# A change to a kernel

A Trainium2 kernel in raw Bass. Each change is traced through the code before it is run; then its result is given, and at the end why.

## The inputs

From the reference program:

~~~python
kernel_name = 'mk_adj_resnorm_d4_adj_r2_917f06'
~~~

The reference program's inputs, by name, type and shape:

~~~text
x: float32 [2048, 64]
adj: float32 [2048, 2048]
L0_gnn_W: float32 [128, 64]
L0_gnn_b: float32 [64]
L1_gnn_t: float32 [1]
L1_gnn_B: float32 [64, 64]
L1_gnn_W1: float32 [65, 128]
L1_gnn_b1: float32 [128]
L1_gnn_W2: float32 [128, 64]
L1_gnn_b2: float32 [64]
L2_gnn_weight: float32 [64, 64]
L2_gnn_bias: float32 [64]
L3_gnn_kernel: float32 [64, 64]
L3_gnn_bias: float32 [64]
~~~

## The kernel

This version passes the check below. Parts that the changes do not touch are left out, as marked.

~~~python
from contextlib import ExitStack
import numpy as np
import concourse.bass as bass
from concourse import mybir
ALU = mybir.AluOpType
ACT = mybir.ActivationFunctionType
AX_X = mybir.AxisListType.X
F32 = mybir.dt.float32
F16 = mybir.dt.float16
BF16 = mybir.dt.bfloat16
I32 = mybir.dt.int32
I16 = mybir.dt.int16
U16 = mybir.dt.uint16
RMAX = bass.bass_isa.ReduceOp.max
P = 128
QD = 32
NQ = P // QD
CW = 512
NEIGHBOURS = 100
LN_EPS = 1e-5
CENTRED = ("b1", "W2", "BT", "WL2", "b2", "b3", "K")
WCOLS = {"WA": 64, "b0": 64, "WB": 64, "W1": 128, **{name: 64 for name in CENTRED}, "I": 64,
         "w1t": 1, "h_bias": 1, "t": 1}
NBLOCKS = 16
CCOLS = {"ident": P, "paired": P, "own": QD, "base": NBLOCKS * QD, "spread": P, "count": NQ * QD, "each": 1}
def column_ranges(widths):
    at, out = 0, {}
    for name, w in widths.items():
        out[name] = (at, at + w)
        at += w
    return out, at
def gnn_kernel(nc, x, adj, wpack, cpack, out):
    N, D = x.shape
    NB = N // P
    NE = N // CW
    NR = NB // NE
    QROWS = N // NQ
    SLOTS = 4
    ALL_SLOTS = 2 * SLOTS
    WR, WTOT = column_ranges(WCOLS)
    CR, CTOT = column_ranges(CCOLS)
    PART_SCALE = [None, 4096.0, 4096.0, 16384.0]
    SUM_SCALE = [None, 1 / 4096.0, 2.0 ** (127 - NEIGHBOURS) / 4096.0, 1 / 16384.0]
    with ExitStack() as ctx:
        def sb(name, shape, dt):
            return ctx.enter_context(nc.sbuf_tensor(name, shape, dt))
        def psum(name, shape, dt):
            return ctx.enter_context(nc.psum_tensor(name, shape, dt))
        def sem(name):
            return ctx.enter_context(nc.semaphore(name))
        stage = sb("stage", [P, SLOTS, NQ, QROWS], F32)
        AT = sb("AT", [P, NB, NE, CW], BF16)
        WT = sb("WT", [P, NE, NB, CW], I16)
        XP = sb("XP", [P, 2, NB, 2 * D], F16)
        X = sb("X", [P, NB, D], F32)
        Z = sb("Z", [P, NB, D], F32)
        XB = sb("XB", [P, NB, D], F32)
        weights = sb("weights", [P, WTOT], F32)
        cb = sb("cb", [P, CTOT], BF16)
        diag = sb("diag", [P, NB, P], F16)
        cnt = sb("cnt", [P, NR, NQ, QD], BF16)
        later = sb("later", [P, 2, CW], BF16)
        sum0 = sb("sum0", [P, 2, CW], F32)
        t = sb("t", [P, NB, D], F32)
        v = sb("v", [P, NB, D + 1], F32)
# ... lines 66 to 86 left out
        inv = sb("inv", [P, NB], F32)
        xs = sb("xs", [P, 8], F32)
        xt0 = diag[:].rearrange("p c n -> p (c n)").bitcast(F32).rearrange("p (k n) -> p k n", k=2)
        sumL, xtL, hid = stage[:, 0], stage[:, 2], stage[:, 3]
        ZP = Z[:].rearrange("p c f -> p (c f)").bitcast(F16).rearrange("p (c f) -> p c f", c=NB)
        psC = psum("psC", [P, NQ, CW], F32)
        psS = psum("psS", [P, CW], F32)
        psN = psum("psN", [P, CW], F32)
        psX = psum("psX", [P, CW], F32)
        psH = psum("psH", [P, CW], F32)
# ... lines 97 to 99 left out
        weights_loaded = sem("weights_loaded")
        filled = [sem(f"filled{i}") for i in range(ALL_SLOTS)]
        transposed = sem("transposed")
        h_bias_ready = sem("h_bias_ready")
        xmax_ready = sem("xmax_ready")
        xmax_all = sem("xmax_all")
        scale_ready = sem("scale_ready")
        inverse_ready = sem("inverse_ready")
# ... lines 108 to 114 left out
        spread_taken = sem("spread_taken")
# ... lines 116 to 122 left out
        deg_taken = sem("deg_taken")
# ... lines 124 to 129 left out
        sum_taken = sem("sum_taken")
        xt_ready = sem("xt_ready")
        xt_taken = sem("xt_taken")
        hid_ready = sem("hid_ready")
        hid_taken = sem("hid_taken")
        z_ready = sem("z_ready")
        z_taken = sem("z_taken")
        dz_ready = sem("dz_ready")
        dense_ready = sem("dense_ready")
        dense_taken = sem("dense_taken")
# ... lines 140 to 159 left out
        def W(name, upto=None):
            return weights[:, WR[name][0]:WR[upto or name][1]]
        def C(name):
            return cb[:, CR[name][0]:CR[name][1]]
        def chunk(e, n=1):
            return slice(NR * e, NR * (e + n))
        def layer_chunk(l, e):
            return NE * l + e
        def parts_count(l, e):
            return 1 if l == 0 else 2 + layer_chunk(l - 1, e)
        def per_node(row):
            return row.unsqueeze(2).to_broadcast([P, row.shape[1], D])
        def per_feature(row, n=NR):
            return row.unsqueeze(1).to_broadcast([P, n, D])
        def natural(cols):
            return cols.rearrange("p (k b h) -> p k h b", b=QD, h=2)
        def sum_bank(l, e):
            if l == 0:
                return psS[:]
            return (psN[:], psS[:])[e % 2] if l == 1 else (psN[:], psC[:, 2], psC[:, 3], psS[:])[e]
        def z_bank(e):
            return (psN[:], psS[:])[e % 2]
        def deg_bank(e):
            return psH if e == 0 else psX
        def dense_bank(l, e):
            if l == 0:
                return psH[:]
            return (psH[:], psH[:], psX[:], psH[:])[e] if l == 1 else (psH[:], psX[:], psC[:, 0], psC[:, 1])[e]
        def turn_bank(e):
            return psC[:, e % 2]
        PAIRS = NQ // 2
        STEPS = NE * NR
        def slot_of(m):
            return m if m < 8 else m - 8 if m < 12 else m - 6 if m < 14 else m - 14
        def fills_before(m):
            return sum(slot_of(k) == slot_of(m) for k in range(m))
        def slot(s):
            if s < SLOTS:
                return stage[:, s]
            flat = WT[:, s // 2].rearrange("p k n -> p (k n)").bitcast(F32)
            return flat[:, (s % 2) * N:(s % 2 + 1) * N].rearrange("p (Q j) -> p Q j", Q=NQ)
# ... lines 201 to 203 left out
        def store(queue, h, q):
            cs = chunk(2 * h, 2)
            queue.dma_start(od[q][:, cs], X[QD * q:QD * (q + 1), cs]).then_inc(stored, 16)
# ... lines 207 to 209 left out
            def load_lower(m):
                if m >= ALL_SLOTS:
                    sp.wait_ge(transposed, m - 8 + 1 if m < 12 else m - 6 + 1)
                for q in range(NQ // 2):
                    sp.dma_start(slot(slot_of(m))[QD * q:QD * (q + 1)], ad[m, q]
                                 ).then_inc(filled[slot_of(m)], 16)
# ... lines 216 to 234 left out
        def _(pool):
            steps = [0]
            def step(ins):
                steps[0] += 1
                ins.then_inc(pool_step, 1)
                pool.wait_ge(pool_step, steps[0])
            def square_relu(e):
                pool.wait_ge(y_ready, e + 1)
                ye = v[:, chunk(e), 0:D]
                nc.gpsimd.tensor_tensor(X[:, chunk(e)], ye, ye, ALU.mult).then_inc(ysq_ready, 1)
            def centre_relu(e):
                pool.wait_ge(ymean_ready, e + 1)
                ye = v[:, chunk(e), 0:D]
                step(nc.gpsimd.tensor_tensor(ye, ye, per_node(ymean[:, chunk(e)]), ALU.add))
            def combine(e):
                te = t[:, chunk(e)]
                pool.wait_ge(ssroot_ready, e + 1)
                step(nc.gpsimd.tensor_tensor(te, v[:, chunk(e), 0:D], per_node(ssroot[:, chunk(e)]), ALU.mult))
                step(nc.gpsimd.tensor_tensor(te, te, XB[:, chunk(e)], ALU.add))
                nc.gpsimd.tensor_tensor(X[:, chunk(e)], te, te, ALU.mult).then_inc(tsq_ready, 1)
            def scale_rows(e):
                pool.wait_ge(root_ready, e + 1)
                nc.gpsimd.tensor_tensor(X[:, chunk(e)], t[:, chunk(e)], per_node(root[:, e, 0]), ALU.mult
                                        ).then_inc(x_ready, 1)
            def add_bias(e):
                pool.wait_ge(z_taken, e + 1)
                nc.gpsimd.tensor_tensor(Z[:, chunk(e)], Z[:, chunk(e)], per_feature(W("b0")), ALU.add
                                        ).then_inc(z_biased, 1)
            def weigh(e):
                pool.wait_ge(deg_taken, e + 1)
                pool.wait_ge(z_biased, e + 1)
                nc.gpsimd.tensor_tensor(Z[:, chunk(e)], Z[:, chunk(e)], per_node(degp[:, chunk(e)]),
                                        ALU.mult).then_inc(dz_ready, 1)
            def l2_root(e):
                pool.wait_ge(ss_ready, e + 1)
                nc.gpsimd.tensor_tensor(ssroot[:, chunk(e)], ss[:, chunk(e)], power[:, 0, 0:NR],
                                        ALU.pow).then_inc(ssroot_ready, 1)
            def var_root(l, e):
                pool.wait_ge(var_ready, layer_chunk(l, e) + 1)
                n = 2 if l == 2 else 1
                nc.gpsimd.tensor_tensor(root[:, e, 0:n], var[:, e, 0:n], power[:, 0:n, 0:NR],
                                        ALU.pow).then_inc(root_ready, 1)
            def diagonals(e):
                pool.wait_ge(deg_taken, e + 1)
                nc.gpsimd.tensor_tensor(diag[:, chunk(e)], C("paired").unsqueeze(1).to_broadcast([P, NR, P]),
                                        ndeg[:, chunk(e)].unsqueeze(2).to_broadcast([P, NR, P]), ALU.mult
                                        ).then_inc(diag_ready, 1)
            def residual(l, e):
                pool.wait_ge(x_ready, layer_chunk(l - 1, e) + 1)
                if l == 1 and e == 0:
                    pool.wait_ge(centred, 1)
                nc.gpsimd.tensor_tensor(XB[:, chunk(e)], X[:, chunk(e)], per_feature(W(f"b{l}")),
                                        ALU.add).then_inc(xb_ready, 1)
            def norm_root(h):
                pool.wait_ge(n2_ready, h + 1)
                cs = chunk(2 * h, 2)
                nc.gpsimd.tensor_tensor(nroot[:, cs], n2[:, cs], power[:, 1, 0:2 * NR], ALU.pow
                                        ).then_inc(nroot_ready, 1)
            nc.gpsimd.memset(power[:, 0], -0.5)
            nc.gpsimd.memset(v[:, :, D:D + 1], LN_EPS)
            nc.gpsimd.memset(power[:, 1], 0.5).then_inc(power_ready, 1)
            pool.wait_ge(power_ready, 1)
            pool.wait_ge(xmax_ready, 1)
            nc.gpsimd.partition_all_reduce(xs[:, 1:2], xs[:, 0:1], P, RMAX).then_inc(xmax_all, 1)
            pool.wait_ge(xmean_ready, 1)
            nc.gpsimd.tensor_tensor(XB[:], X[:], per_node(xmean[:]), ALU.add).then_inc(xc_ready, 1)
            pool.wait_ge(own_weights_loaded, 16)
            add_bias(0)
            weigh(0)
            for e in range(1, NE):
                add_bias(e)
            pool.wait_ge(xc_ready, 1)
            pool.wait_ge(consts_loaded, 16)
            for e in range(NE - 2):
                square_relu(e)
                centre_relu(e)
                l2_root(e)
                combine(e)
                var_root(0, e)
                scale_rows(e)
                weigh(e + 1)
                diagonals(e)
                residual(1, e)
            diagonals(2)
# ... lines 319 to 323 left out
            var_root(0, 3)
            pool.wait_ge(parts_ready, parts_count(1, 3))
            residual(1, 2)
            residual(1, 3)
# ... lines 328 to 339 left out
        def _(act):
            def load_upper(m):
                if m >= ALL_SLOTS:
                    act.wait_ge(transposed, m - 8 + 1 if m < 12 else m - 6 + 1)
                for q in range(NQ // 2, NQ):
                    act.dma_start(slot(slot_of(m))[QD * q:QD * (q + 1)], ad[m, q]
                                  ).then_inc(filled[slot_of(m)], 16)
            def split_high():
                act.wait_ge(inverse_ready, 1)
                nc.scalar.activation(XP[:, 0, :, 0:D], X[:], ACT.Copy, scale=xs[:, 4:5]).then_inc(high_ready, 1)
            def take_z(e):
                act.wait_ge(z_ready, e + 1)
                nc.scalar.activation(Z[:, chunk(e)], z_bank(e)[:, 0:NR * D].rearrange("p (r f) -> p r f", r=NR),
                                     ACT.Copy).then_inc(z_taken, 1)
            def take_xt(l, e):
                act.wait_ge(xt_ready, NE * l + e + 1)
                if l == 0 and e == 0:
                    act.wait_ge(scale_ready, 1)
                if l == 0 and e >= 2:
                    act.wait_ge(z_ready, e - 1)
                to = xt0[:, e % 2] if l == 0 else xtL[:, e]
                scale = xs[:, 3:4] if l == 0 else SUM_SCALE[1]
                nc.scalar.activation(to, psX[:], ACT.Copy, scale=scale).then_inc(xt_taken, 1)
            def take_counts(e):
                act.wait_ge(counts_ready, e + 1)
                nc.scalar.activation(cnt[:].rearrange("p r (k h) b -> p (r k) h b", h=2), natural(psH[:]),
                                     ACT.Copy).then_inc(counts_taken, 1)
            def take_spread(e):
                act.wait_ge(spread_ready, e + 1)
                nc.scalar.activation(natural(later[:, e % 2]), psH[:].rearrange("p (k h b) -> p k h b", h=2, b=QD),
                                     ACT.Copy).then_inc(spread_taken, 1)
            def take_sum(l, e):
                i = layer_chunk(l, e)
                act.wait_ge(sum_ready, i + 1)
                if l == 0 and e >= 2:
                    act.wait_ge(dense_ready, i - 1)
                to = sum0[:, e % 2] if l == 0 else sumL[:, e]
                scale = xs[:, 3:4] if l == 0 else SUM_SCALE[l]
                nc.scalar.activation(to.rearrange("p (k h b) -> p k h b", h=2, b=QD), natural(sum_bank(l, e)),
                                     ACT.Copy, scale=scale).then_inc(sum_taken, 1)
            def take_chain(i, h):
                act.wait_ge(chain_ready, PAIRS * i + h + 1)
                e, m = i // NR, i % NR
                tiles = slice(NQ * m + PAIRS * h, NQ * m + PAIRS * (h + 1))
                nc.scalar.activation(WT[:, e, tiles], psC[:, PAIRS * h:PAIRS * (h + 1)], ACT.Relu
                                     ).then_inc(chain_taken, 1)
            def take_step(i):
                for h in range(PAIRS):
                    take_chain(i, h)
            def take_turned(e):
                act.wait_ge(turned, e + 1)
                nc.scalar.activation(XP[:, 0, chunk(e)], turn_bank(e).rearrange("p (Q f) -> p Q f", Q=NQ),
                                     ACT.Copy).then_inc(turned_taken, 1)
            def take_hidden(e):
                act.wait_ge(hid_ready, e + 1)
                if e == 0:
                    act.wait_ge(h_bias_ready, 1)
                nc.scalar.activation(hid[:, e], psX[:], ACT.Tanh, bias=W("h_bias")).then_inc(hid_taken, 1)
            def squares(l, e):
                act.wait_ge(dense_taken, layer_chunk(l, e) + 1)
                nc.scalar.activation(v[:, chunk(e), 0:D], t[:, chunk(e)], ACT.Square, scale=0.125
                                     ).then_inc(square_ready, 1)
            def norm_tanh(e):
                act.wait_ge(norm_ready, e + 1)
                nc.scalar.activation(tanh[:, chunk(e)], norm[:, chunk(e)], ACT.Tanh).then_inc(tanh_ready, 1)
            def norm_squares(e):
                act.wait_ge(dense_ready, layer_chunk(3, e) + 1)
                rows = dense_bank(3, e).rearrange("p (r f) -> p r f", r=NR)[:, :, D:2 * D]
                nc.scalar.activation(v[:, chunk(e), 0:D], rows, ACT.Square).then_inc(sq_ready, 1)
# ... lines 409 to 415 left out
            def take_logs(h):
                act.wait_ge(atanh_in, h + 1)
                cs = chunk(2 * h, 2)
                nc.scalar.activation(logs[:, 0, cs], norm[:, cs], ACT.Ln, bias=1.0, scale=1.0)
                nc.scalar.activation(logs[:, 1, cs], norm[:, cs], ACT.Ln, bias=1.0, scale=-1.0).then_inc(ln_ready, 1)
            load_upper(0)
            for q in range(NQ // 2, NQ):
# ... lines 423 to 428 left out
            take_xt(0, 0)
            load_upper(6)
            load_upper(7)
            take_counts(0)
            take_xt(0, 1)
            load_upper(8)
            take_spread(0)
            take_sum(0, 0)
            take_z(0)
            take_step(0)
            load_upper(9)
            take_xt(0, 2)
            take_z(1)
            load_upper(10)
            take_step(1)
            take_xt(0, 3)
            load_upper(11)
            take_z(2)
            take_z(3)
            take_counts(1)
            load_upper(12)
            take_step(2)
            load_upper(13)
            take_spread(1)
            take_step(3)
            load_upper(14)
            take_sum(0, 1)
            take_step(4)
            load_upper(15)
            take_step(5)
            take_counts(2)
            take_step(6)
            take_spread(2)
            take_step(7)
            take_sum(0, 2)
            take_step(8)
            take_xt(1, 0)
            take_step(9)
            take_hidden(0)
            take_counts(3)
            take_sum(0, 3)
            take_spread(3)
            take_step(10)
            take_xt(1, 1)
            take_step(11)
            take_hidden(1)
            take_step(12)
            take_xt(1, 2)
            take_step(13)
            take_hidden(2)
            take_step(14)
            take_sum(1, 0)
            take_xt(1, 3)
            take_sum(1, 1)
            take_hidden(3)
            take_step(15)
            squares(1, 0)
            take_sum(1, 2)
            squares(1, 1)
# ... lines 488 to 528 left out
        def _(dve):
            steps = [0]
            def step(ins):
                steps[0] += 1
                ins.then_inc(dve_step, 1)
                dve.wait_ge(dve_step, steps[0])
            def transposes(m):
                e, r = m // NR, m % NR
                dve.wait_ge(filled[slot_of(m)], 16 * NQ * (fills_before(m) + 1))
                halves = slot(slot_of(m)).rearrange("p Q j -> p (Q j)").bitcast(BF16).rearrange(
                    "p (k h c a w) -> p k h c a w", k=2, h=2, a=QD, w=2)
                to = AT[:, :, e, P * r:P * (r + 1)].rearrange("p c (k b h) -> p k c b h", k=2, h=2)
                nc.vector.transpose(to[:, :, :, :, 0], halves[:, :, 0, :, :, 1])
                nc.vector.transpose(to[:, :, :, :, 1], halves[:, :, 1, :, :, 1]).then_inc(transposed, 1)
            def split(l, e, rows, scale):
                parts = ZP[:, chunk(e)] if l == 2 else XP[:, l % 2, chunk(e)]
                step(nc.vector.tensor_scalar(parts[:, :, 0:D], rows, scale, None, ALU.mult))
                nc.vector.scalar_tensor_tensor(parts[:, :, D:2 * D], rows, scale, parts[:, :, 0:D],
                                               ALU.mult, ALU.subtract).then_inc(parts_ready, 1)
            def take_degrees(e):
                cs = chunk(e)
                dve.wait_ge(deg_ready, e + 1)
                step(nc.vector.tensor_scalar(degp[:, cs], deg_bank(e)[:, cs], 1.0, 1.0, ALU.add, ALU.max))
                step(nc.vector.scalar_tensor_tensor(floor[:, cs], degp[:, cs], 1e-24, degp[:, cs], ALU.mult, ALU.mult))
                nc.vector.tensor_scalar(ndeg[:, cs], deg_bank(e)[:, cs], -1.0, None, ALU.mult).then_inc(deg_taken, 1)
            def add_own_part(e):
                rows = dense_bank(0, e)[:, 0:NR * D].rearrange("p (r f) -> p r f", r=NR)
                dve.wait_ge(dz_ready, e + 1)
                dve.wait_ge(dense_ready, e + 1)
                nc.vector.tensor_tensor(t[:, chunk(e)], rows, Z[:, chunk(e)], ALU.add).then_inc(dense_taken, 1)
            def relu0(e):
                dve.wait_ge(dense_taken, e + 1)
                nc.vector.tensor_scalar(v[:, chunk(e), 0:D], t[:, chunk(e)], 0.0, None, ALU.max).then_inc(y_ready, 1)
            def sums0(e):
                cs = chunk(e)
                dve.wait_ge(y_ready, e + 1)
                step(nc.vector.tensor_reduce(ymean[:, cs], v[:, cs, 0:D], AX_X, ALU.add))
                nc.vector.tensor_scalar(ymean[:, cs], ymean[:, cs], -1.0 / D, None, ALU.mult).then_inc(ymean_ready, 1)
                dve.wait_ge(ysq_ready, e + 1)
                step(nc.vector.tensor_reduce(ss[:, cs], X[:, cs], AX_X, ALU.add))
                nc.vector.tensor_tensor(ss[:, cs], ss[:, cs], floor[:, cs], ALU.max).then_inc(ss_ready, 1)
            def variance0(e):
                dve.wait_ge(tsq_ready, e + 1)
                step(nc.vector.tensor_reduce(var[:, e, 1], X[:, chunk(e)], AX_X, ALU.add))
                nc.vector.tensor_scalar(var[:, e, 0], var[:, e, 1], 1.0 / D, LN_EPS, ALU.mult, ALU.add
                                        ).then_inc(var_ready, 1)
            def split1(e):
                dve.wait_ge(x_ready, e + 1)
                split(1, e, X[:, chunk(e)], PART_SCALE[1])
            def centre(first, last):
                k = CENTRED.index(last) - CENTRED.index(first) + 1
                rows = W(first, last).rearrange("p (k f) -> p k f", f=D)
                step(nc.vector.tensor_reduce(wmean[:, 0:k], rows, AX_X, ALU.add))
                nc.vector.scalar_tensor_tensor(rows, wmean[:, 0:k].unsqueeze(2).to_broadcast([P, k, D]), -1.0 / D,
                                               rows, ALU.mult, ALU.add).then_inc(centred, 1)
            def activate0(e):
                ye = v[:, chunk(e), 0:D]
                dve.wait_ge(dense_taken, e + 1)
                step(nc.vector.tensor_scalar(ye, t[:, chunk(e)], 0.0, None, ALU.max))
                step(nc.vector.tensor_tensor(u[:], ye, ye, ALU.mult))
                step(nc.vector.tensor_reduce(ss[:, chunk(e)], u[:], AX_X, ALU.add))
                nc.vector.tensor_tensor(ss[:, chunk(e)], ss[:, chunk(e)], floor[:, chunk(e)], ALU.max
                                        ).then_inc(ss_ready, 1)
                step(nc.vector.tensor_reduce(ymean[:, chunk(e)], ye, AX_X, ALU.add))
                step(nc.vector.scalar_tensor_tensor(ye, per_node(ymean[:, chunk(e)]), -1.0 / D, ye, ALU.mult, ALU.add))
# ... lines 594 to 618 left out
            def add_residual(l, e):
                i = layer_chunk(l, e)
                rows = dense_bank(l, e)[:, 0:NR * D].rearrange("p (r f) -> p r f", r=NR)
                dve.wait_ge(xb_ready, i - NE + 1)
                dve.wait_ge(dense_ready, i + 1)
                nc.vector.tensor_tensor(t[:, chunk(e)], rows, XB[:, chunk(e)], ALU.add).then_inc(dense_taken, 1)
# ... lines 625 to 633 left out
            def exp_map(e):
                cs = chunk(e)
                dve.wait_ge(tanh_ready, e + 1)
                step(nc.vector.tensor_tensor(gain[:, cs], gain[:, cs], tanh[:, cs], ALU.mult))
                step(nc.vector.tensor_tensor(u[:], t[:, cs], per_node(gain[:, cs]), ALU.mult))
                split(3, e, u[:], PART_SCALE[3])
# ... lines 640 to 668 left out
            def add_projected(e):
                dve.wait_ge(projected, e + 1)
                if e == 0:
                    dve.wait_ge(xb_ready, 3 * NE)
                nc.vector.tensor_tensor(t[:, chunk(e)], t[:, chunk(e)], XB[:, chunk(e)], ALU.add
                                        ).then_inc(dense_taken, 1)
# ... lines 675 to 682 left out
            step(nc.vector.tensor_scalar(xs[:, 2:3], xs[:, 2:3], 2.0 ** -100, 2.0 ** 100, ALU.max, ALU.min))
            nc.vector.tensor_scalar(xs[:, 3:4], xs[:, 2:3], 2.0 ** -14, None, ALU.mult).then_inc(scale_ready, 1)
            dve.wait_ge(scale_ready, 1)
            nc.vector.reciprocal(xs[:, 4:5], xs[:, 3:4]).then_inc(inverse_ready, 1)
            step(nc.vector.tensor_reduce(xmean[:], X[:], AX_X, ALU.add))
            nc.vector.tensor_scalar(xmean[:], xmean[:], -1.0 / D, None, ALU.mult).then_inc(xmean_ready, 1)
            dve.wait_ge(high_ready, 1)
            dve.wait_ge(inverse_ready, 1)
            nc.vector.scalar_tensor_tensor(XP[:, 0, :, D:2 * D], X[:], xs[:, 4:5], XP[:, 0, :, 0:D],
                                           ALU.mult, ALU.subtract).then_inc(parts_ready, 1)
            transposes(2)
            transposes(3)
            transposes(4)
            take_degrees(0)
            transposes(5)
            dve.wait_ge(weights_loaded, 16)
            nc.vector.scalar_tensor_tensor(W("h_bias"), W("w1t"), W("t"), W("h_bias"), ALU.mult, ALU.add
                                           ).then_inc(h_bias_ready, 1)
# ... lines 701 to 704 left out
            transposes(7)
            sums0(0)
            transposes(8)
            transposes(9)
            variance0(0)
            transposes(10)
            split1(0)
            take_degrees(1)
            add_own_part(1)
            relu0(1)
            transposes(11)
            sums0(1)
            transposes(12)
            transposes(13)
            take_degrees(2)
            variance0(1)
            transposes(14)
            split1(1)
            add_own_part(2)
            transposes(15)
            activate0(2)
            centre("W2", "K")
# ... lines 727 to 775 left out
        def _(pe):
            def sum_block(l, e, c):
                if c % NR == 0 and l == 2:
                    pe.wait_ge(turned_taken, c // NR + 1)
                if c % NR == 0 and l != 2:
                    pe.wait_ge(parts_ready, parts_count(l, c // NR))
                if c == 0:
                    if l == 0 and e >= 1:
                        pe.wait_ge(sum_taken, e)
                        pe.wait_ge(z_taken, NE)
                    if l == 1:
                        if e == 0:
                            pe.wait_ge(z_taken, NE)
                        else:
                            pe.wait_ge(sum_taken, NE + e - 1)
                    if l == 2 and (e == 0 or e == NE - 1):
                        pe.wait_ge(sum_taken, 2 * NE)
                    if l == 2:
                        pe.wait_ge(chain_taken, PAIRS * NR * (e + 1))
                    if l == 3:
                        pe.wait_ge(sum_taken, layer_chunk(l - 1, e) + 1)
                matrix = WT[:, e, c].bitcast(BF16) if l == 2 else AT[:, c, e]
                last = c == NB - 1 and l >= 2
                ins = nc.tensor.matmul(sum_bank(l, e), XP[:, l % 2, c], matrix, start=(c == 0), stop=last)
                if last:
                    ins.then_inc(sum_ready, 1)
            def sums(l, e, groups):
                for c in range(NR * groups.start, NR * groups.stop):
                    sum_block(l, e, c)
            def add_own(l, e):
                if l == 1:
                    pe.wait_ge(diag_ready, e + 1)
                for r in range(NR):
                    c = NR * e + r
                    ins = nc.tensor.matmul(sum_bank(l, e)[:, P * r:P * (r + 1)], XP[:, l % 2, c],
                                           diag[:, c] if l == 1 else C("paired"), start=False, stop=(r == NR - 1))
                ins.then_inc(sum_ready, 1)
            def transpose_x(l, e):
                j = NE * l + e
                if j >= 1:
                    pe.wait_ge(xt_taken, j)
                if l == 1 and e >= 1:
                    pe.wait_ge(hid_taken, e)
                if l == 1 and e < 2:
                    pe.wait_ge(deg_taken, NE - 1 + e)
                pe.wait_ge(parts_ready, parts_count(l, e))
                for r in range(NR):
                    ins = nc.tensor.matmul(psX[:, P * r:P * (r + 1)], XP[:, l % 2, NR * e + r], C("ident"),
                                           start=True, stop=True)
                ins.then_inc(xt_ready, 1)
            def own_part(e):
                pe.wait_ge(xt_taken, e + 1)
                if e % 2 == 1:
                    pe.wait_ge(sum_taken, 1)
                if e >= 2:
                    pe.wait_ge(z_taken, e - 1)
                if e == 0:
                    pe.wait_ge(own_weights_loaded, 16)
                for r in range(NR):
                    ins = nc.tensor.matmul(z_bank(e)[:, D * r:D * (r + 1)], xt0[:, e % 2, P * r:P * (r + 1)], W("WA"),
                                           start=True, stop=True)
                ins.then_inc(z_ready, 1)
            def counts(e, cols=slice(0, CW)):
                if e >= 1:
                    pe.wait_ge(dense_taken, e)
                for k in range(NR):
                    one = C("count")[:, QD * k:QD * (k + 1)]
                    for g in range(NQ):
                        ins = nc.tensor.matmul(psH[QD * g:QD * (g + 1), cols], one, AT[:, NQ * g + k, e, cols],
                                               start=(k == 0), stop=(k == NR - 1))
                if cols.stop == CW:
                    ins.then_inc(counts_ready, 1)
            def sum_cols(e, first, last, between=None):
                cols = slice(P * first, P * last)
                for c in range(NB):
                    nc.tensor.matmul(psS[:, cols], XP[:, 0, c], AT[:, c, e, cols], start=(c == 0), stop=False)
                    if between is not None and c == NB // 2 - 1:
                        between()
                for r in range(first, last):
                    ins = nc.tensor.matmul(psS[:, P * r:P * (r + 1)], XP[:, 0, NR * e + r], C("paired"), start=False,
                                           stop=(r == last - 1))
                if last == NR:
                    ins.then_inc(sum_ready, 1)
            def spread(e):
                pe.wait_ge(counts_taken, e + 1)
                nc.tensor.matmul(psH[:], C("spread"), cnt[:].rearrange("p r Q b -> p (r Q b)"), start=True, stop=True
                                 ).then_inc(spread_ready, 1)
            def degrees(e):
                pe.wait_ge(spread_taken, 1) if e == 0 else pe.wait_ge(counts_taken, e + 1)
                if e >= 2:
                    pe.wait_ge(deg_taken, e)
                if e == NE - 1:
                    pe.wait_ge(hid_taken, 1)
                for r in range(NR):
                    c = NR * e + r
                    ins = nc.tensor.matmul(deg_bank(e)[:, c:c + 1], cnt[:, r].rearrange("p Q b -> p (Q b)"),
                                           C("each"), start=True, stop=True)
                ins.then_inc(deg_ready, 1)
            def chain(i):
                e, m = i // NR, i % NR
                if m == 0:
                    pe.wait_ge(spread_taken, e + 1)
                for h in range(PAIRS):
                    if i >= 1:
                        pe.wait_ge(chain_taken, PAIRS * (i - 1) + h + 1)
                    for q in range(PAIRS * h, PAIRS * (h + 1)):
                        rows = slice(QD * q, QD * (q + 1))
                        for g in range(NQ):
                            c = NQ * m + g
                            nc.tensor.matmul(psC[QD * g:QD * (g + 1), q], C("base")[rows, QD * c:QD * (c + 1)],
                                             later[rows, e % 2], start=True, stop=False)
                    for q in range(PAIRS * h, PAIRS * (h + 1)):
                        rows = slice(QD * q, QD * (q + 1))
                        for g in range(NQ):
                            ins = nc.tensor.matmul(psC[QD * g:QD * (g + 1), q], C("own")[rows],
                                                   AT[rows, NQ * m + g, e], start=False, stop=True)
                    ins.then_inc(chain_ready, 1)
            def turn(e):
                pe.wait_ge(parts_ready, parts_count(2, e))
# ... lines 895 to 897 left out
                for q in range(NQ):
                    for g in range(NQ):
                        ins = nc.tensor.matmul(turn_bank(e)[QD * g:QD * (g + 1), P * q:P * (q + 1)],
                                               C("ident")[:, QD * q:QD * (q + 1)], ZP[:, NQ * e + g],
                                               start=True, stop=True)
                ins.then_inc(turned, 1)
            def hidden(e):
                pe.wait_ge(xt_taken, NE + e + 1)
                if e == 0:
                    pe.wait_ge(weights_loaded, 16)
                nc.tensor.matmul(psX[:], W("W1"), xtL[:, e], start=True, stop=True).then_inc(hid_ready, 1)
            def dense(l, e):
                i = layer_chunk(l, e)
                bank = dense_bank(l, e)
                pe.wait_ge(sum_taken, i + 1)
                if l == 0:
                    pe.wait_ge(spread_taken, e + 1)
                    if e == 0:
                        pe.wait_ge(deg_taken, 1)
                        pe.wait_ge(weights_loaded, 16)
                if l == 1:
                    pe.wait_ge(hid_taken, e + 1)
                    if e == 0:
                        pe.wait_ge(centred, 2)
                        pe.wait_ge(dense_taken, NE)
                    if e == 1 or e == 3:
                        pe.wait_ge(dense_taken, NE + e // 2 + 1)
                    if e == 2:
                        pe.wait_ge(hid_taken, NE)
                if l == 2:
                    pe.wait_ge(dense_taken, 2 * NE)
                if l == 3:
                    pe.wait_ge(dense_taken, i - NE + 1)
                for r in range(NR):
                    cols = slice(P * r, P * (r + 1))
                    to = bank[:, D * r:D * (r + 1)]
                    if l == 0:
                        ins = nc.tensor.matmul(to, sum0[:, e % 2, cols], W("WB"), start=True, stop=True)
                    if l == 1:
                        nc.tensor.matmul(to, hid[:, e, cols], W("W2"), start=True, stop=False)
                        ins = nc.tensor.matmul(to, sumL[:, e, cols], W("BT"), start=False, stop=True)
                    if l == 2:
                        ins = nc.tensor.matmul(to, sumL[:, e, cols], W("WL2"), start=True, stop=True)
                    if l == 3:
                        ins = nc.tensor.matmul(bank[:, 2 * D * r:2 * D * (r + 1)], sumL[:, e, cols], W("K", "I"),
                                               start=True, stop=True)
                ins.then_inc(dense_ready, 1)
            every = range(NE)
            late = range(NE - 1, NE)
            first = slice(0, 2 * P)
            second = slice(2 * P, CW)
            most = slice(0, 3 * P)
            rest = slice(3 * P, CW)
            def spread_first():
                spread(0)
            pe.wait_ge(consts_loaded, 16)
            pe.wait_ge(transposed, 2)
            counts(0, first)
            transpose_x(0, 0)
            sum_cols(0, 0, 2)
            pe.wait_ge(transposed, 4)
            counts(0, second)
            transpose_x(0, 1)
            sum_cols(0, 2, 4, spread_first)
            own_part(0)
            degrees(0)
            chain(0)
            transpose_x(0, 2)
            own_part(1)
            dense(0, 0)
            chain(1)
            transpose_x(0, 3)
            own_part(2)
            own_part(3)
            for e in range(1, NE - 1):
                pe.wait_ge(transposed, NR * (e + 1))
                counts(e)
                for c in range(NB):
                    sum_block(0, e, c)
                    if c == 1:
                        chain(NR * e - 2)
                    if c == 5:
                        spread(e)
                        degrees(e)
                    if c == 11:
                        chain(NR * e - 1)
                add_own(0, e)
                chain(NR * e)
                dense(0, e)
                if e == 1:
                    chain(NR * e + 1)
                    sums(1, 0, range(0, 1))
                if e == 2:
                    transpose_x(1, 0)
                    chain(NR * e + 1)
                    hidden(0)
            e = NE - 1
            pe.wait_ge(transposed, NB - 1)
            counts(e, most)
            pe.wait_ge(sum_taken, e)
            sum_cols(e, 0, 3)
            pe.wait_ge(transposed, NB)
            counts(e, rest)
            sum_cols(e, 3, 4)
            degrees(e)
            spread(e)
            sums(1, 0, range(1, 2))
            chain(10)
            dense(0, e)
            transpose_x(1, 1)
            hidden(1)
            chain(11)
            sums(1, 1, range(0, 2))
            chain(12)
            transpose_x(1, 2)
            sums(1, 0, range(2, 3))
            chain(13)
            hidden(2)
            sums(1, 1, range(2, 3))
            chain(14)
            sums(1, 0, late)
            add_own(1, 0)
            transpose_x(1, 3)
            sums(1, 1, late)
            add_own(1, 1)
            hidden(3)
            dense(1, 0)
            chain(15)
            sums(1, 2, every)
            add_own(1, 2)
            dense(1, 1)
# ... lines 1029 to 1061 left out
    def twice(w):
        return np.concatenate([w, w], axis=0)
    def on_all(v):
        return np.broadcast_to(v.reshape(1, -1), (P, v.size))
# ... lines 1066 to 1086 left out
    spread = fine & (((m < NBLOCKS) & (block == m) & (quarter == q)) | ((m == NBLOCKS) & (quarter > q)))
# ... lines 1088 to 1093 left out
def kernel(**inputs):
# ... lines 1095 to 1102 left out
    args = [nc.dram_tensor(name, a.shape, mybir.dt.from_np(a.dtype), kind="ExternalInput").ap()
            for name, a in arrays.items()]
    out = nc.dram_tensor("out", arrays["x"].shape, F32, kind="ExternalOutput").ap()
# ... lines 1106 to 1109 left out
~~~

## The check

Each version is built for the chip and then run in the instruction-level simulator with its race detector on. The run must end, and the outputs must be finite and agree with the reference within bounds. A version can fail by a data race, a semaphore race, a deadlock, NaN or inf, wrong values, a read of memory that it has not written, or a refusal by the build. The simulator fills memory that was never written with NaN and refuses most reads of bytes that still belong to an earlier tile. The race detector takes semaphore waits and drains, with what follows from them, as order. Queue order serves between TensorE's matmuls and transposes, except in the row-tile case below; on another engine it does not order a compute instruction's write after an earlier compute instruction's read, whatever the distance. It also counts as data races, when nothing orders them, two engines on one PSUM bank and 32-partition quadrant, reads included; two matmuls from different row tiles of one tiling mode into one bank and quadrant; and two Pool instructions in which different Q7 cores both read or both write the same 16 partitions, the cores being counted from each operand's start partition. A wait on an engine's compute instruction covers its earlier compute instructions. Most reads of SBUF or PSUM bytes last written under another tensor's name are refused, padding included.

## Change 1, to the kernel above

~~~diff
--- before.py
+++ after.py
@@ -59,6 +59,7 @@
         cb = sb("cb", [P, CTOT], BF16)
         diag = sb("diag", [P, NB, P], F16)
         cnt = sb("cnt", [P, NR, NQ, QD], BF16)
+        W1P = sb("W1P", [P, 3, P], BF16)
         later = sb("later", [P, 2, CW], BF16)
         sum0 = sb("sum0", [P, 2, CW], F32)
         t = sb("t", [P, NB, D], F32)
@@ -87,7 +88,8 @@
         inv = sb("inv", [P, NB], F32)
         xs = sb("xs", [P, 8], F32)
         xt0 = diag[:].rearrange("p c n -> p (c n)").bitcast(F32).rearrange("p (k n) -> p k n", k=2)
-        sumL, xtL, hid = stage[:, 0], stage[:, 2], stage[:, 3]
+        sumL, hid = stage[:, 0], stage[:, 3]
+        xtL = stage[:, 2].rearrange("p Q j -> p (Q j)").bitcast(F16).rearrange("p (k n) -> p k n", n=CW)
         ZP = Z[:].rearrange("p c f -> p (c f)").bitcast(F16).rearrange("p (c f) -> p c f", c=NB)
         psC = psum("psC", [P, NQ, CW], F32)
         psS = psum("psS", [P, CW], F32)
@@ -101,6 +103,7 @@
         filled = [sem(f"filled{i}") for i in range(ALL_SLOTS)]
         transposed = sem("transposed")
         h_bias_ready = sem("h_bias_ready")
+        w1_step = sem("w1_step")
         xmax_ready = sem("xmax_ready")
         xmax_all = sem("xmax_all")
         scale_ready = sem("scale_ready")
@@ -178,12 +181,12 @@
                 return psS[:]
             return (psN[:], psS[:])[e % 2] if l == 1 else (psN[:], psC[:, 2], psC[:, 3], psS[:])[e]
         def z_bank(e):
-            return (psN[:], psS[:])[e % 2]
+            return psN[:]
         def deg_bank(e):
             return psH if e == 0 else psX
         def dense_bank(l, e):
             if l == 0:
-                return psH[:]
+                return (psN[:], psN[:], psH[:], psH[:])[e]
             return (psH[:], psH[:], psX[:], psH[:])[e] if l == 1 else (psH[:], psX[:], psC[:, 0], psC[:, 1])[e]
         def turn_bank(e):
             return psC[:, e % 2]
@@ -298,6 +301,13 @@
             nc.gpsimd.partition_all_reduce(xs[:, 1:2], xs[:, 0:1], P, RMAX).then_inc(xmax_all, 1)
             pool.wait_ge(xmean_ready, 1)
             nc.gpsimd.tensor_tensor(XB[:], X[:], per_node(xmean[:]), ALU.add).then_inc(xc_ready, 1)
+            pool.wait_ge(weights_loaded, 16)
+            for k in range(3):
+                nc.gpsimd.tensor_copy(W1P[:, k], W("W1")).then_inc(w1_step, 1)
+                pool.wait_ge(w1_step, 2 * k + 1)
+                if k < 2:
+                    nc.gpsimd.tensor_tensor(W("W1"), W("W1"), W1P[:, k], ALU.subtract).then_inc(w1_step, 1)
+                    pool.wait_ge(w1_step, 2 * k + 2)
             pool.wait_ge(own_weights_loaded, 16)
             add_bias(0)
             weigh(0)
@@ -310,9 +320,9 @@
                 centre_relu(e)
                 l2_root(e)
                 combine(e)
+                weigh(e + 1)
                 var_root(0, e)
                 scale_rows(e)
-                weigh(e + 1)
                 diagonals(e)
                 residual(1, e)
             diagonals(2)
@@ -358,7 +368,7 @@
                 if l == 0 and e >= 2:
                     act.wait_ge(z_ready, e - 1)
                 to = xt0[:, e % 2] if l == 0 else xtL[:, e]
-                scale = xs[:, 3:4] if l == 0 else SUM_SCALE[1]
+                scale = xs[:, 3:4] if l == 0 else 1.0
                 nc.scalar.activation(to, psX[:], ACT.Copy, scale=scale).then_inc(xt_taken, 1)
             def take_counts(e):
                 act.wait_ge(counts_ready, e + 1)
@@ -394,7 +404,8 @@
                 act.wait_ge(hid_ready, e + 1)
                 if e == 0:
                     act.wait_ge(h_bias_ready, 1)
-                nc.scalar.activation(hid[:, e], psX[:], ACT.Tanh, bias=W("h_bias")).then_inc(hid_taken, 1)
+                nc.scalar.activation(hid[:, e], psX[:], ACT.Tanh, bias=W("h_bias"), scale=SUM_SCALE[1]
+                                     ).then_inc(hid_taken, 1)
             def squares(l, e):
                 act.wait_ge(dense_taken, layer_chunk(l, e) + 1)
                 nc.scalar.activation(v[:, chunk(e), 0:D], t[:, chunk(e)], ACT.Square, scale=0.125
@@ -429,59 +440,59 @@
             take_xt(0, 0)
             load_upper(6)
             load_upper(7)
+            take_xt(0, 1)
+            take_z(0)
+            take_xt(0, 2)
+            load_upper(8)
+            take_z(1)
             take_counts(0)
-            take_xt(0, 1)
-            load_upper(8)
+            take_xt(0, 3)
+            take_z(2)
+            load_upper(9)
             take_spread(0)
             take_sum(0, 0)
-            take_z(0)
+            take_z(3)
+            load_upper(10)
             take_step(0)
-            load_upper(9)
-            take_xt(0, 2)
-            take_z(1)
-            load_upper(10)
+            load_upper(11)
             take_step(1)
-            take_xt(0, 3)
-            load_upper(11)
-            take_z(2)
-            take_z(3)
+            take_step(2)
+            load_upper(12)
             take_counts(1)
-            load_upper(12)
-            take_step(2)
             load_upper(13)
             take_spread(1)
+            take_sum(0, 1)
+            load_upper(14)
             take_step(3)
-            load_upper(14)
-            take_sum(0, 1)
             take_step(4)
             load_upper(15)
             take_step(5)
+            take_xt(1, 0)
             take_counts(2)
             take_step(6)
             take_spread(2)
+            take_sum(0, 2)
             take_step(7)
-            take_sum(0, 2)
+            take_hidden(0)
             take_step(8)
-            take_xt(1, 0)
+            take_xt(1, 1)
             take_step(9)
-            take_hidden(0)
+            take_hidden(1)
+            take_step(10)
             take_counts(3)
             take_sum(0, 3)
             take_spread(3)
-            take_step(10)
-            take_xt(1, 1)
             take_step(11)
-            take_hidden(1)
             take_step(12)
             take_xt(1, 2)
             take_step(13)
             take_hidden(2)
             take_step(14)
+            take_step(15)
             take_sum(1, 0)
             take_xt(1, 3)
             take_sum(1, 1)
             take_hidden(3)
-            take_step(15)
             squares(1, 0)
             take_sum(1, 2)
             squares(1, 1)
@@ -693,8 +704,8 @@
             transposes(2)
             transposes(3)
             transposes(4)
+            transposes(5)
             take_degrees(0)
-            transposes(5)
             dve.wait_ge(weights_loaded, 16)
             nc.vector.scalar_tensor_tensor(W("h_bias"), W("w1t"), W("t"), W("h_bias"), ALU.mult, ALU.add
                                            ).then_inc(h_bias_ready, 1)
@@ -705,22 +716,22 @@
             transposes(7)
             sums0(0)
             transposes(8)
+            take_degrees(1)
             transposes(9)
+            add_own_part(1)
+            relu0(1)
             variance0(0)
             transposes(10)
             split1(0)
-            take_degrees(1)
-            add_own_part(1)
-            relu0(1)
+            sums0(1)
             transposes(11)
-            sums0(1)
             transposes(12)
-            transposes(13)
             take_degrees(2)
             variance0(1)
+            transposes(13)
+            add_own_part(2)
+            split1(1)
             transposes(14)
-            split1(1)
-            add_own_part(2)
             transposes(15)
             activate0(2)
             centre("W2", "K")
@@ -780,12 +791,9 @@
                 if c % NR == 0 and l != 2:
                     pe.wait_ge(parts_ready, parts_count(l, c // NR))
                 if c == 0:
-                    if l == 0 and e >= 1:
-                        pe.wait_ge(sum_taken, e)
-                        pe.wait_ge(z_taken, NE)
                     if l == 1:
                         if e == 0:
-                            pe.wait_ge(z_taken, NE)
+                            pe.wait_ge(dense_taken, 2)
                         else:
                             pe.wait_ge(sum_taken, NE + e - 1)
                     if l == 2 and (e == 0 or e == NE - 1):
@@ -816,8 +824,8 @@
                     pe.wait_ge(xt_taken, j)
                 if l == 1 and e >= 1:
                     pe.wait_ge(hid_taken, e)
-                if l == 1 and e < 2:
-                    pe.wait_ge(deg_taken, NE - 1 + e)
+                if l == 1 and e != 1:
+                    pe.wait_ge(deg_taken, 2 + e)
                 pe.wait_ge(parts_ready, parts_count(l, e))
                 for r in range(NR):
                     ins = nc.tensor.matmul(psX[:, P * r:P * (r + 1)], XP[:, l % 2, NR * e + r], C("ident"),
@@ -825,10 +833,8 @@
                 ins.then_inc(xt_ready, 1)
             def own_part(e):
                 pe.wait_ge(xt_taken, e + 1)
-                if e % 2 == 1:
-                    pe.wait_ge(sum_taken, 1)
-                if e >= 2:
-                    pe.wait_ge(z_taken, e - 1)
+                if e >= 1:
+                    pe.wait_ge(z_taken, e)
                 if e == 0:
                     pe.wait_ge(own_weights_loaded, 16)
                 for r in range(NR):
@@ -836,8 +842,12 @@
                                            start=True, stop=True)
                 ins.then_inc(z_ready, 1)
             def counts(e, cols=slice(0, CW)):
-                if e >= 1:
-                    pe.wait_ge(dense_taken, e)
+                if e == 1:
+                    pe.wait_ge(deg_taken, 1)
+                if e == 2:
+                    pe.wait_ge(spread_taken, 2)
+                if e == NE - 1:
+                    pe.wait_ge(dense_taken, NE - 1)
                 for k in range(NR):
                     one = C("count")[:, QD * k:QD * (k + 1)]
                     for g in range(NQ):
@@ -864,8 +874,10 @@
                 pe.wait_ge(spread_taken, 1) if e == 0 else pe.wait_ge(counts_taken, e + 1)
                 if e >= 2:
                     pe.wait_ge(deg_taken, e)
+                if e == 2:
+                    pe.wait_ge(xt_taken, NE + 1)
                 if e == NE - 1:
-                    pe.wait_ge(hid_taken, 1)
+                    pe.wait_ge(hid_taken, 2)
                 for r in range(NR):
                     c = NR * e + r
                     ins = nc.tensor.matmul(deg_bank(e)[:, c:c + 1], cnt[:, r].rearrange("p Q b -> p (Q b)"),
@@ -904,8 +916,11 @@
             def hidden(e):
                 pe.wait_ge(xt_taken, NE + e + 1)
                 if e == 0:
-                    pe.wait_ge(weights_loaded, 16)
-                nc.tensor.matmul(psX[:], W("W1"), xtL[:, e], start=True, stop=True).then_inc(hid_ready, 1)
+                    pe.wait_ge(w1_step, 5)
+                    pe.wait_ge(deg_taken, 3)
+                for k in range(3):
+                    ins = nc.tensor.matmul(psX[:], W1P[:, k], xtL[:, e], start=(k == 0), stop=(k == 2))
+                ins.then_inc(hid_ready, 1)
             def dense(l, e):
                 i = layer_chunk(l, e)
                 bank = dense_bank(l, e)
@@ -913,8 +928,10 @@
                 if l == 0:
                     pe.wait_ge(spread_taken, e + 1)
                     if e == 0:
-                        pe.wait_ge(deg_taken, 1)
+                        pe.wait_ge(z_taken, NE)
                         pe.wait_ge(weights_loaded, 16)
+                    if e == 1:
+                        pe.wait_ge(dense_taken, 1)
                 if l == 1:
                     pe.wait_ge(hid_taken, e + 1)
                     if e == 0:
@@ -948,65 +965,69 @@
             second = slice(2 * P, CW)
             most = slice(0, 3 * P)
             rest = slice(3 * P, CW)
-            def spread_first():
-                spread(0)
             pe.wait_ge(consts_loaded, 16)
             pe.wait_ge(transposed, 2)
             counts(0, first)
             transpose_x(0, 0)
-            sum_cols(0, 0, 2)
+            sum_cols(0, 0, 2, lambda: transpose_x(0, 1))
+            own_part(0)
+            transpose_x(0, 2)
+            own_part(1)
             pe.wait_ge(transposed, 4)
             counts(0, second)
-            transpose_x(0, 1)
-            sum_cols(0, 2, 4, spread_first)
-            own_part(0)
+            transpose_x(0, 3)
+            own_part(2)
+            sum_cols(0, 2, 4, lambda: spread(0))
+            own_part(3)
             degrees(0)
             chain(0)
-            transpose_x(0, 2)
-            own_part(1)
             dense(0, 0)
             chain(1)
-            transpose_x(0, 3)
-            own_part(2)
-            own_part(3)
-            for e in range(1, NE - 1):
-                pe.wait_ge(transposed, NR * (e + 1))
-                counts(e)
-                for c in range(NB):
-                    sum_block(0, e, c)
-                    if c == 1:
-                        chain(NR * e - 2)
-                    if c == 5:
-                        spread(e)
-                        degrees(e)
-                    if c == 11:
-                        chain(NR * e - 1)
-                add_own(0, e)
-                chain(NR * e)
-                dense(0, e)
-                if e == 1:
-                    chain(NR * e + 1)
-                    sums(1, 0, range(0, 1))
-                if e == 2:
-                    transpose_x(1, 0)
-                    chain(NR * e + 1)
-                    hidden(0)
+            pe.wait_ge(transposed, 6)
+            counts(1, first)
+            pe.wait_ge(sum_taken, 1)
+            sum_cols(1, 0, 2)
+            chain(2)
+            pe.wait_ge(transposed, 8)
+            counts(1, second)
+            sum_cols(1, 2, 4, lambda: spread(1))
+            degrees(1)
+            chain(3)
+            dense(0, 1)
+            chain(4)
+            pe.wait_ge(transposed, 10)
+            counts(2, first)
+            pe.wait_ge(sum_taken, 2)
+            sum_cols(2, 0, 2)
+            chain(5)
+            transpose_x(1, 0)
+            pe.wait_ge(transposed, 12)
+            counts(2, second)
+            chain(6)
+            sum_cols(2, 2, 4, lambda: spread(2))
+            degrees(2)
+            chain(7)
+            dense(0, 2)
+            sums(1, 0, range(0, 1))
+            hidden(0)
+            chain(8)
+            transpose_x(1, 1)
+            chain(9)
+            hidden(1)
             e = NE - 1
             pe.wait_ge(transposed, NB - 1)
             counts(e, most)
             pe.wait_ge(sum_taken, e)
             sum_cols(e, 0, 3)
+            sums(1, 0, range(1, 2))
+            chain(10)
             pe.wait_ge(transposed, NB)
             counts(e, rest)
             sum_cols(e, 3, 4)
             degrees(e)
             spread(e)
-            sums(1, 0, range(1, 2))
-            chain(10)
+            chain(11)
             dense(0, e)
-            transpose_x(1, 1)
-            hidden(1)
-            chain(11)
             sums(1, 1, range(0, 2))
             chain(12)
             transpose_x(1, 2)
@@ -1015,6 +1036,7 @@
             hidden(2)
             sums(1, 1, range(2, 3))
             chain(14)
+            chain(15)
             sums(1, 0, late)
             add_own(1, 0)
             transpose_x(1, 3)
@@ -1022,7 +1044,6 @@
             add_own(1, 1)
             hidden(3)
             dense(1, 0)
-            chain(15)
             sums(1, 2, every)
             add_own(1, 2)
             dense(1, 1)
~~~

### Trace

1. Hunks in order.
- New SBUF `W1P` [P,3,128] BF16, 768 bytes per partition.
- `xtL` becomes an F16 view of `stage[:, 2]`, with `sumL` and `hid` unchanged.
- New semaphore `w1_step`.
- `z_bank` is always psN. `dense_bank(0, e)` is psN, psN, psH, psH.
- Pool splits W1 into three BF16 parts. `weigh(e + 1)` moves before `var_root`.
- `take_xt(1, e)` uses scale 1.0, and `take_hidden` carries `SUM_SCALE[1]`.
- The ACT queue is reordered, and so is the DVE queue (`take_degrees`, `add_own_part`, `split1`, `transposes`).
- PE waits change in `sum_block`, `transpose_x`, `own_part`, `counts`, `degrees`, `hidden` and `dense`.
- The PE body is unrolled.

2. Are the W1P steps ordered? k=0: the copy raises `w1_step` to 1 and Pool waits for 1; the subtraction raises it to 2 and Pool waits for 2. k=1 gives 3 and 4, k=2 gives 5. `hidden(0)` waits `w1_step, 5`. Pool first waits `weights_loaded, 16`, and `h_bias` written by DVE lies in other columns. This is ordered.

3. Is the F16 `xtL` right in size and value? With N=2048, `stage[:, 2]` holds 2048 F32, or 4096 F16, so k=8 and indices 0..3 exist. psX holds transposed F16 parts of XP, each 128 columns high and low, so a copy at scale 1.0 is exact. ACT computes func(scale*in+bias), so 1/4096 moves correctly into Tanh without scaling `h_bias`. BF16 against F16 operands already occurs with XP and AT. The values hold.

4. Does `take_xt(1, 0)` overwrite a live slot 2? The last fill of slot 2 is m=10. `transpose_x(1, 0)` waits `parts_ready` 2 from `split1(0)`, which follows `transposes(10)` on DVE, so the wait covers it. `hid` is slot 3, m=11; PE has waited `transposed` 12 before `hidden(0)`.

5. psN. `own_part(e)` for e>=1 waits `z_taken, e`. `dense(0, 0)` waits `z_taken` 4. `dense(0, 1)` waits `dense_taken` 1. `sums(1, 0, range(0, 1))` waits `dense_taken` 2. Each waits for the preceding reader, and `dense(0, 2)` and `dense(0, 3)` use psH, so the open group in psN is not disturbed.

6. psH. The `counts(0)` bank is read before `spread(0)` by `counts_taken` 1; `degrees(0)` waits `spread_taken` 1; `counts(1)` waits `deg_taken` 1; `counts(2)` waits `spread_taken` 2; `dense(0, 2)` waits `spread_taken` 3; `counts(3)` waits `dense_taken` 3. Clean. The half-column `counts` groups are each complete before the next start clears the bank's bits.

7. psX. `degrees(1)` follows `own_part(3)`, which waited `xt_taken` 4. `transpose_x(1, 0)` waits `deg_taken` 2. `degrees(2)` waits `xt_taken` 5. `hidden(0)` waits `deg_taken` 3. `transpose_x(1, 1)` waits `hid_taken` 1. `degrees(3)` waits `hid_taken` 2. `transpose_x(1, 2)` must then wait for the read of `degrees(3)`, `deg_taken` 4. The bank is protected through here.

8. Do the queues cycle in the first chunks? DVE `take_degrees(1)` needs `degrees(1)`, which needs `counts_taken` 2. ACT reaches `take_counts(1)` after `take_step(2)` and `load_upper(12)`, which waits `transposed` 7, already met by `transposes(6)` before it. `add_own_part(1)` needs `weigh(1)`, now ahead of `var_root(0, 0)`; had it stayed after, `variance0(0)` behind `add_own_part(1)` would close a cycle. The move resolves it.

9. Middle trip, e=2. `counts(2, first)` needs `transposed` 10. `transpose_x(1, 0)` needs `split1(0)`, which needs `x_ready` 1. `transposed` 12 needs `transposes(11)`, after `sums0(1)`, which needs `ysq_ready` 2; Pool gets there after `residual(1, 0)`, which waits `centred` 1. The first `centre` call is in unseen lines and is not guessed at. `take_degrees(2)` then follows `degrees(2)`. `add_own_part(2)` needs `weigh(2)`, before `var_root(0, 1)`. No cycle is visible.

10. The rewritten wait in `transpose_x`: `if l == 1 and e != 1: pe.wait_ge(deg_taken, 2 + e)`. By value: e=0 waits for 2, e=1 skips, e=2 waits for 4, e=3 waits for 5. The old line, `e < 2` with `NE - 1 + e`, gave 3 and 4 and nothing for e=3. Can `deg_taken` reach 5?

11. The increment is the last instruction of `take_degrees(e)`: `.then_inc(deg_taken, 1)`, one per call. Each call waits `deg_ready, e + 1`, and `degrees` raises `deg_ready` once per call, with e=0, 1, 2 and 3 in the PE body. Printed calls of `take_degrees` are 0, 1 and 2; the call for 3 is in left-out DVE lines. A fifth would need `deg_ready` 5 and `chunk(4)`, columns 16..19 of 16-column tiles. So the maximum is 4.

12. Is the call with e=3 made? Yes: after `add_own(1, 0)` the body has `transpose_x(1, 3)`. PE stops there for ever on `deg_taken` >= 5. ACT then stands at `take_xt(1, 3)` on `xt_ready` 8, so `take_sum(1, 1)` and everything behind it stop too. Nothing later on PE can raise `deg_taken`, since PE itself is blocked and an increment from DVE needs another degrees result.

13. Remaining places. `later[:, e % 2]`: `spread(2)` is issued after `chain(3)`, so rewriting half 0 is ordered; `spread(3)` comes after `chain(7)`. `cnt` is rewritten only after a `counts_ready` that follows the previous `degrees`. `sum0[:, 0]` in `take_sum(0, 2)` waits `dense_ready` 1. Diag against xt0: `diagonals(0)` follows the `z_taken` 4 wait of `add_bias(3)`. Slots 4 and 5 (`WT[:, 2]`) are consumed long before `take_step(8)`; slots 6 and 7 before `take_step(12)`, since PE has waited `transposed` 16. No race found.

14. Weighing: the bank moves, the W1 split and the new order all close on printed lines. The wait for 5 on a semaphore that tops out at 4 is met on every schedule, and no earlier fault was found. The forecast is a hang on PE at `transpose_x(1, 3)`. The remaining doubt is only that unseen lines might raise `deg_taken` once more.

Verdict before the run: it deadlocks (chance of passing: 4 in 100).

### Result

The version deadlocked.

~~~text
DeadlockException: Deadlock detected!
simulate(): machine quiescent with 34 timeline(s) still parked — deadlock:
  core 0 I-2011: parked on SemWait { wait: SyncWait { sync_type: semaphore, id: 134, ant_name: Some("deg_taken"), wait_mode: sem_ge_imm, wait_value: Some(5), wait_reg: None }, receive_overhead_ns: 12 }
  core 0 I-210: parked on SemWait { wait: SyncWait { sync_type: semaphore, id: 154, ant_name: Some("var_ready"), wait_mode: sem_ge_imm, wait_value: Some(5), wait_reg: None }, receive_overhead_ns: 35 }
  core 0 I-425: parked on SemWait { wait: SyncWait { sync_type: semaphore, id: 142, ant_name: Some("xt_ready"), wait_mode: sem_ge_imm, wait_value: Some(8), wait_reg: None }, receive_overhead_ns: 8 }
[cut]
~~~

## Trying a fix

Steps 10 to 12 found it: the PE timeline I-2011 is parked on `deg_taken` >= 5, and I-425 on `xt_ready` >= 8. A repair must limit `2 + e` to e=0 and e=2, which follow `degrees(1)` and `degrees(3)` in psX. The message is cut.

~~~diff
--- before.py
+++ after.py
@@ -825,5 +825,5 @@
                 if l == 1 and e >= 1:
                     pe.wait_ge(hid_taken, e)
-                if l == 1 and e != 1:
+                if l == 1 and e % 2 == 0:
                     pe.wait_ge(deg_taken, 2 + e)
                 pe.wait_ge(parts_ready, parts_count(l, e))
~~~

The waits left are for 2 and 4, both reachable. `transpose_x(1, 3)` keeps `hid_taken` 3 and follows the `deg_taken` 4 wait of `transpose_x(1, 2)` on PE, so psX stays ordered. `transpose_x(1, 1)` follows the `deg_taken` 3 wait of `hidden(0)`. No space or count changes. A fault in the tail, which the hang hid, is the remaining risk; the printed lines show none, so a pass is likely. Chance of passing: 88 in 100.

The patched version passed the check.

The run confirms that the one-line patch cures the hang and that no other fault shows; the patched version was not run on a chip. It drops only the impossible wait at e=3 and gives up no overlap and no part of the change. "A repair must limit" is too strong: any threshold of at most 4 at e=3 would end this hang.

## Why change 1 failed

The deciding rule comes from the code's increment count: a wait for at least a count can end only if the increments issued without passing that wait reach the count. Before the change, `e < 2` kept `NE - 1 + e` at 3 and 4, within the total, and admitted no wait at e=3. A chip would hang too: the Trainium skill's page "Debugging Trainium Hangs" names an unsatisfiable semaphore wait as a cause.

The trace in hindsight. The forecast of a hang was right, and by the true cause. Steps 10 to 12 decided it, and they hold. Step 11 rested on left-out DVE lines for the call `take_degrees(3)`, and step 9 left the first `centre` call open. The patched version ran to the end, so the left-out lines do make `deg_taken` 4 reachable and the middle-trip order does not deadlock. Its pass bears out the closures on banks, the W1 split and buffer reuse for the simulator only.

To carry over. When a wait's condition or threshold changes, evaluate the threshold at every index now admitted, and compare it with the number of increments that can arrive without that wait being passed.
